# A change to a kernel

A Trainium2 kernel in Tile for eight cores. Each change is traced through the code before it is run; then its result is given, and at the end why.

## The inputs

From the reference program:

~~~python
kernel_name = 'mk_xattn_seq_d1_seqx_r4_17b4b7'
~~~

The reference program's inputs, by name, type and shape, before any split over the cores:

~~~text
x: bfloat16 [8, 512, 320]
ctx_2048: bfloat16 [8, 512, 512]
fside_S_0: bfloat16 [512]
L0_xattn_W_q: bfloat16 [320, 320]
L0_xattn_W_k: bfloat16 [512, 320]
L0_xattn_W_v: bfloat16 [512, 320]
L0_xattn_W_k_ip: bfloat16 [512, 320]
L0_xattn_W_v_ip: bfloat16 [512, 320]
L0_xattn_W_out: bfloat16 [320, 320]
L0_xattn_b_out: bfloat16 [320]
~~~

## The kernel

This version passes the check below.

~~~python
import numpy as np
import ml_dtypes
import concourse.bass as bass
from concourse import mybir
from contextlib import ExitStack
F32 = mybir.dt.float32
BF = mybir.dt.bfloat16
I32 = mybir.dt.int32
ACT = mybir.ActivationFunctionType
ALU = mybir.AluOpType
AX = mybir.AxisListType
ENG = mybir.EngineType
HEADS = [0, 2, 4, 6, 1, 3, 5, 7, 8, 10, 12, 14, 9, 11, 13, 15, 16, 18, 17, 19]
BLK = [0, 0, 1, 1, 2]
SLOT = [h if h < 8 else (h + 4 if h < 16 else h - 8) for h in range(20)]
QORD = [0, 1, 4, 2, 3]
WCH = [0, 2, 1]
TK = [128, 128, 128, 124]
NU = 20
GUARD_STEP = 5
GROUPS = {1: (0,), 2: (1,), 3: (2,), 5: (3, 4), 7: (5, 6), 10: (7, 8, 9), 12: (10, 11), 15: (12, 13, 14), 18: (15, 16, 17)}
BOUND2 = 120.0 ** 2
def input_shard_spec():
    return {
        "x": (("core_a", "core_b", "hbm"), None, None),
        "ctx_2048": (("core_a", "core_b", "hbm"), None, None),
    }
def _const():
    ident = np.eye(128, dtype=np.float32)
    ind = np.zeros((128, 32), np.float32)
    mq = np.zeros((128, 5, 20), np.float32)
    mv = np.zeros((128, 3, 32), np.float32)
    par = np.zeros((128, 5), np.float32)
    one = np.zeros((128, 5), np.float32)
    for p in range(128):
        ind[p, p // 32] = 1.0
        for blk in range(3):
            c = blk * 128 + (p if blk < 2 else p % 64)
            if blk < 2 or p < 64:
                sl = SLOT[c // 16]
                mv[p, blk, 16 + sl if sl < 12 else sl - 12] = 1
        g, odd = p // 32, (p // 16) % 2
        for quad in range(5):
            want = quad % 2 if quad < 4 else (0 if g < 2 else 1)
            par[p, quad] = 1.0 if odd == want else 0.0
            if odd == want:
                mq[p, quad, SLOT[HEADS[quad * 4 + g]]] = 1
            one[p, quad] = 1.0 if (odd != want and p % 16 == 0) else 0.0
    f = np.concatenate([mq.reshape(128, 100), mv.reshape(128, 96), par, one], 1)
    b = np.concatenate([ident, ind], 1)
    return b.astype(ml_dtypes.bfloat16), f.astype(np.float32)
def kernel(tc, ins, outs):
    nc = tc.nc
    with ExitStack() as st:
        _body(tc, nc, ins, outs[0], st)
def _body(tc, nc, ins, out, st):
    x, ctx, fs = ins["x"], ins["ctx_2048"], ins["fside_S_0"]
    Wq, Wk, Wv = ins["L0_xattn_W_q"], ins["L0_xattn_W_k"], ins["L0_xattn_W_v"]
    Wki, Wvi = ins["L0_xattn_W_k_ip"], ins["L0_xattn_W_v_ip"]
    Wo, bo = ins["L0_xattn_W_out"], ins["L0_xattn_b_out"]
    b_np, f_np = _const()
    b_d = nc.inline_tensor(b_np, name="c_ident")
    f_d = nc.inline_tensor(f_np, name="c_masks")
    PS = bass.MemoryType.PSUM
    pe, dve, act, pool = nc.tensor, nc.vector, nc.scalar, nc.gpsimd
    cst = st.enter_context(tc.tile_pool(name="cst", bufs=1))
    wk = st.enter_context(tc.tile_pool(name="wk", bufs=3))
    fw = st.enter_context(tc.tile_pool(name="fw", bufs=2))
    def ct(shape, dt, name):
        return cst.tile(shape, dt, name=name)
    ctx_sb = ct([128, 4, 512], BF, "ctx_sb")
    x_sb = ct([128, 4, 384], BF, "x_sb")
    wq_sb = ct([128, 3, 384], BF, "wq_sb")
    wk_sb = ct([128, 4, 384], BF, "wk_sb")
    wvg_sb = ct([128, 4, 324], BF, "wvg_sb")
    wki_sb = ct([128, 4, 384], BF, "wki_sb")
    wvi_sb = ct([128, 4, 384], BF, "wvi_sb")
    wf_sb = ct([128, 4, 320], BF, "wf_sb")
    fs_sb = ct([128, 4], BF, "fs_sb")
    cb = ct([128, 160], BF, "cb")
    fm = ct([128, 206], F32, "fm")
    ident, ind = cb[:, 0:128], cb[:, 128:160]
    ctxT = ct([128, 4, 512], BF, "ctxT")
    xT = ct([128, 3, 512], BF, "xT")
    qM = ct([128, 4, 5, 128], BF, "qM")
    kM = ct([128, 5, 512], BF, "kM")
    sq = ct([128, 2, 5, 512], BF, "sq")
    R = ct([128, 20, 128], BF, "R")
    W = ct([128, 5, 128], BF, "W")
    M = ct([128, 4, 512], BF, "M")
    VG = ct([128, 4, 20, 32], BF, "VG")
    E21 = ct([128, 32], BF, "E21")
    ones = ct([128, 128], BF, "ones")
    warm = ct([128, 512], BF, "warm")
    kbd = ct([128, 5, 20, 4], BF, "kbd")
    vbd = ct([128, 3, 32, 4], BF, "vbd")
    ipkv = ct([128, 2, 3, 4], F32, "ipkv")
    ipsq = ct([128, 4, 4], BF, "ipsq")
    ipr = ct([128, 4], F32, "ipr")
    fs32 = ct([128, 4], F32, "fs32")
    gm = ct([128, 8], F32, "gm")
    okb = ct([128, 2], BF, "okb")
    cnt = ct([1, 4], F32, "cnt")
    flag = ct([1, 1], I32, "flag")
    zp = ct([128, 4, 512], BF, "zprev")
    Fs = [ct([128, 512], BF, "F%d" % i) for i in range(2)]
    def r4(w):
        return w.rearrange("(k p) c -> p k c", p=128)
    sy, sc_ = nc.sync, nc.scalar
    act.preload_act_table_set("natural_log_exp_and_others")
    sy.dma_start(cb[:], b_d[:, :])
    sy.dma_start(ctx_sb[:, 0, :], ctx[0, 0:128, :])
    sy.dma_start(ctx_sb[:, 1, :], ctx[0, 128:256, :])
    sy.dma_start(ctx_sb[:, 2:4, :], r4(ctx[0, 256:512, :]))
    pool.dma_start(fm[:], f_d[:, :])
    sy.dma_start(x_sb[:, :, 0:320], r4(x[0]))
    sy.dma_start(wk_sb[:, :, 0:320], r4(Wk[:, :]))
    sy.dma_start(wq_sb[:, 0:2, 0:320], r4(Wq[0:256, :]))
    sy.dma_start(wq_sb[0:64, 2, 0:320], Wq[256:320, :])
    sy.dma_start(wvg_sb[:, :, 0:320], r4(Wv[:, :]))
    dve.memset(warm[:], 0.0)
    pool.memset(x_sb[:, :, 320:384], 0.0)
    pool.memset(wq_sb[64:128, 2, 0:320], 0.0)
    pool.memset(ones[:], 1.0)
    pool.memset(E21[:], 0.0)
    pool.memset(E21[:, 21:22], 1.0)
    pool.memset(VG[:, :, :, 21:32], 0.0)
    pool.memset(VG[:, :, :, 16:17], 1.0)
    pool.memset(wf_sb[:, 1, :], 0.0)
    pool.memset(wf_sb[:, 3, :], 0.0)
    pool.memset(W[:], 0.0)
    Wr = W[:].rearrange("p q (g r) -> p q g r", g=4)
    for quad in range(5):
        for want, gs in (((quad % 2, slice(0, 4)),) if quad < 4 else ((0, slice(0, 2)), (1, slice(2, 4)))):
            r = 16 * (1 - want)
            pool.memset(Wr[:, quad, gs, r:r + 1], -1.0)
    pool.memset(zp[:], 0.0)
    for F in Fs:
        pool.memset(F[:, 240:256], 0.0)
        pool.memset(F[:, 240:241], 1.0)
        pool.memset(F[:, 416:512], 0.0)
    sy.dma_start(wki_sb[:, :, 0:320], r4(Wki[:, :]))
    sy.dma_start(wvi_sb[:, :, 0:320], r4(Wvi[:, :]))
    sy.dma_start(wf_sb[:, 0, :], Wo[0:128, :])
    sy.dma_start(wf_sb[:, 2, :], Wo[128:256, :])
    sy.dma_start(wf_sb[0:64, 1, :], Wo[256:320, :])
    sy.dma_start(wf_sb[112:113, 1, :], bo[:].rearrange("(o c) -> o c", o=1))
    sy.dma_start(fs_sb[:], fs[:].rearrange("(k p) -> p k", p=128))
    for w in (wk_sb, wq_sb, wki_sb, wvi_sb):
        pool.tensor_copy(w[:, :, 320:384], w[:, :, 256:320])
    yp = st.enter_context(tc.tile_pool(name="yp", bufs=3, space=PS))
    op = st.enter_context(tc.tile_pool(name="op", bufs=1, space=PS))
    evs = [0]
    def evac(o, i):
        evs[0] += 1
        (dve.tensor_copy if evs[0] % 2 else act.copy)(o, i)
    def k_mm(blk, t):
        for kc in range(4):
            pe.matmul(t[:], wk_sb[:, kc, blk * 128:(blk + 1) * 128], ctxT[:, kc, :], start=kc == 0, stop=kc == 3)
    def q_mm(blk, t):
        for kc in range(3):
            pe.matmul(t[:], wq_sb[:, kc, blk * 128:(blk + 1) * 128], xT[:, kc, :], start=kc == 0, stop=kc == 2)
    def k_of(blk, t, engs, mm=True):
        if mm:
            k_mm(blk, t)
        for q, e in zip([q for q in range(5) if BLK[q] == blk], engs):
            p, o = fm[:, 196 + q:197 + q], fm[:, 201 + q:202 + q]
            if e is dve:
                dve.tensor_scalar(kM[:, q, :], t[:], p, o, ALU.mult, ALU.add)
            else:
                act.activation(kM[:, q, :], t[:], ACT.Identity, bias=o, scale=p)
            pool.tensor_tensor(sq[:, 0, q, :], kM[:, q, :], kM[:, q, :], ALU.mult)
    def q_of(blk, t, engs):
        q_mm(blk, t)
        tv = t[:].rearrange("p (b s) -> p b s", b=4)
        for q, e in zip([q for q in range(5) if BLK[q] == blk], engs):
            p = fm[:, 196 + q:197 + q]
            if e is dve:
                dve.tensor_scalar(qM[:, :, q, :], tv, p, None, ALU.mult)
            else:
                act.mul(qM[:, :, q, :], tv, p)
            sv = sq[:, 1, q, :].rearrange("p (b s) -> p b s", b=4)
            pool.tensor_tensor(sv, qM[:, :, q, :], qM[:, :, q, :], ALU.mult)
    def ytile(shape, dt=F32):
        return yp.tile(shape, dt, name="y", tag="y")
    def gram(j):
        n = 128 * (j + 1)
        t = ytile([128, 512])
        for ec in range(4):
            pe.matmul(t[:, :n], ctxT[:, ec, j * 128:(j + 1) * 128], ctxT[:, ec, 0:n], start=ec == 0, stop=ec == 3)
        def diag():
            (act.copy if j == 1 else dve.tensor_copy)(M[:, j, n - 128:n], t[:, n - 128:n])
        def off():
            if j:
                act.mul(M[:, j, 0:n - 128], t[:, 0:n - 128], 2.0)
        return diag, off
    def ipnorm_a():
        dve.tensor_tensor(ipsq[:], ctxT[:, :, 508:512], ctxT[:, :, 508:512], ALU.mult)
        dve.tensor_copy(wvg_sb[:, :, 320:324], ctxT[:, :, 508:512])
    def ipnorm_b():
        t = ytile([128, 4])
        for ec in range(4):
            pe.matmul(t[:], ones[:], ipsq[:, ec, :], start=ec == 0, stop=ec == 3)
        dve.tensor_scalar(ipr[:], t[:], 1e-24, float(2.0 ** 20), ALU.max, ALU.mult)
    def ipnorm_c():
        act.activation(ipr[:], ipr[:], ACT.Ln)
        act.activation(ipr[:], ipr[:], ACT.Exp, scale=-0.5)
    def ipnorm_d():
        dve.tensor_scalar(ipr[:], ipr[:], 1024.0, None, ALU.mult)
    def vg(tb):
        t = ytile([128, 324])
        for ec in range(4):
            pe.matmul(t[:], ctxT[:, ec, tb * 128:(tb + 1) * 128], wvg_sb[:, ec, :], start=ec == 0, stop=ec == 3)
        act.copy(VG[:, tb, 0:16, 0:16].rearrange("p (b a g) d -> p b a g d", b=2, a=2),
                 t[:, 0:256].rearrange("p (b g a d) -> p b a g d", b=2, g=4, a=2))
        act.copy(VG[:, tb, 16:20, 0:16].rearrange("p (a g) d -> p a g d", a=2),
                 t[:, 256:320].rearrange("p (g a d) -> p a g d", g=2, a=2))
        dve.tensor_tensor(VG[:, tb, :, 17:21], t[:, 320:324].unsqueeze(1).broadcast_to([128, 20, 4]),
                          ipr[:].unsqueeze(1).broadcast_to([128, 20, 4]), ALU.mult)
    def ipw_a():
        dve.tensor_copy(fs32[:], fs_sb[:])
        t = ytile([128, 2, 3, 4])
        for z, w in enumerate((wki_sb, wvi_sb)):
            for blk in range(3):
                for ec in range(4):
                    pe.matmul(t[:, z, blk, :], w[:, ec, blk * 128:blk * 128 + 128], ctxT[:, ec, 508:512],
                              start=ec == 0, stop=ec == 3)
        act.copy(ipkv[:], t[:])
        for z, blk in enumerate(BLK):
            pool.tensor_tensor(kbd[:, z, :, :], fm[:, z * 20:z * 20 + 20].unsqueeze(2).broadcast_to([128, 20, 4]),
                               ipkv[:, 0, blk, :].unsqueeze(1).broadcast_to([128, 20, 4]), ALU.mult)
        for blk in range(3):
            off = 100 + blk * 32
            pool.tensor_tensor(vbd[:, blk, :, :], fm[:, off:off + 32].unsqueeze(2).broadcast_to([128, 32, 4]),
                               ipkv[:, 1, blk, :].unsqueeze(1).broadcast_to([128, 32, 4]), ALU.mult)
    def ipw_b():
        t = ytile([128, 320])
        for kc in range(3):
            pe.matmul(t[:], vbd[:, kc, :, :].rearrange("p u n -> p (u n)"), wf_sb[:, WCH[kc], :], start=kc == 0, stop=kc == 2)
        act.copy(wf_sb[0:32, 3, :], t[0:32, :])
        act.copy(wf_sb[64:112, 1, :], t[64:112, :])
    P, Z = {}, {}
    def stiles():
        return [sp.tile([128, 2, 512], F32, name="S%d" % i, tag="S%d" % i) for i in range(2)]
    def scores_at(kq_, qq_, pt):
        S = stiles()
        for tb in range(4):
            for g in range(4):
                pe.matmul(S[g // 2][:, g % 2, tb * 128:(tb + 1) * 128], kq_(32 * g, tb), qq_(32 * g),
                          start=True, stop=True, tile_position=(32 * g, 0))
        for hf in range(2):
            act.activation(pt[:, 2 * hf:2 * hf + 2, :, :].rearrange("p g t s -> p g (t s)"), S[hf][:], ACT.Exp, scale=0.25)
    def sq_of(u):
        return u // 5, QORD[u % 5]
    def scores(u):
        sb, quad = sq_of(u)
        if u not in P:
            P[u] = wk.tile([128, 4, 4, 128], BF, name="P", tag="P", bufs=6)
        scores_at(lambda r, tb: kM[r:r + 32, quad, tb * 128:(tb + 1) * 128], lambda r: qM[r:r + 32, sb, quad, :], P[u])
    def Y_at(p, z, i, parts=1):
        m = TK[i]
        w = 4 // parts
        zv = z[:m, i, :].rearrange("p (g s) -> p g s", g=4)
        for c in range(0, 4, w):
            y = ytile([128, w, 128])
            for j in range(i, 4):
                k = TK[j]
                pe.matmul(y[:m, :, :], M[:k, j, i * 128:i * 128 + m], p[:k, c:c + w, j, :], start=j == i, stop=j == 3)
            dve.tensor_tensor(zv[:, c:c + w, :], y[:m, :, :], p[:m, c:c + w, i, :], ALU.mult)
    def zadd(z, a, b, e):
        m = TK[b]
        e.tensor_tensor(z[:m, a, :], z[:m, a, :], z[:m, b, :], ALU.add)
    def Y(u, i, parts=1):
        if u not in Z:
            Z[u] = wk.tile([128, 4, 512], BF, name="Z", tag="Z", bufs=5)
        Y_at(P[u], Z[u], i, parts)
    def outp_mm(o, p, z, v, zs):
        for j in range(4):
            k = TK[j]
            for g in range(4):
                pe.matmul(o[32 * g:32 * g + 32, :], v(k, j, g), p[:k, g, j, :],
                          start=j == 0, stop=False, tile_position=(0, 32 * g))
        for j in zs:
            for g in range(4):
                pe.matmul(o[32 * g:32 * g + 32, :], E21[:], z[:, j, g * 128:(g + 1) * 128],
                          start=False, stop=j == zs[-1], tile_position=(0, 32 * g))
    def outp_at(p, z, v, r, zs):
        o = op.tile([128, 128], F32, name="O", tag="O")
        outp_mm(o, p, z, v, zs)
        act.copy(r, o[:])
    def rix(sb, quad):
        if sb == 0:
            return QORD.index(quad)
        return sb * 5 + (quad if sb < 3 else QORD.index(quad))
    def outp(us):
        n = len(us)
        o = op.tile([128, n, 128], F32, name="O", tag="O")
        lo = min(rix(*sq_of(u)) for u in us)
        for u in us:
            sb, quad = sq_of(u)
            outp_mm(o[:, rix(sb, quad) - lo, :], P[u], Z[u], lambda k, j, g: VG[:k, j, quad * 4 + g, :], (0, 2))
        act.copy(R[:, lo:lo + n, :], o[:])
    fin = {}
    U4 = "p (u n) -> p u n"
    def bc(a, n):
        return a.unsqueeze(2).broadcast_to([128, a.shape[1], n])
    def fin0(sb):
        d = fin[sb] = {}
        n = d["n"] = 20 if sb < 3 else 12
        t = ytile([128, 20, 32], BF)
        for quad in QORD if sb < 3 else QORD[0:3]:
            b, a = divmod(quad, 2)
            if quad < 4:
                dst = t[:, b * 12:b * 12 + 8, :].rearrange("p (g a) r -> p a g r", a=2)[:, a]
            else:
                dst = t[:, 8:12, :].rearrange("p (g a) r -> p a g r", a=2)
            pe.transpose(dst, R[:, rix(sb, quad), :], ident)
        T = d["T"] = fw.tile([128, 20, 32], BF, name="Tt", tag="Tt")
        act.copy(T[:, 0:n, :], t[:, 0:n, :])
        d["sc"] = fw.tile([128, 8, 20], F32, name="sc", tag="sc")
        d["big"] = fw.tile([128, 4, 20, 4], F32, name="big", tag="big")
    def fin0b(sb):
        d = fin[sb]
        i = ytile([128, 80])
        for quad in range(5):
            pe.matmul(i[:], qM[:, sb, quad, :], kbd[:, quad, :, :].rearrange("p u n -> p (u n)"),
                      start=quad == 0, stop=quad == 4)
        ips = d["ips"] = fw.tile([128, 80], F32, name="ips", tag="ips")
        act.copy(ips[:], i[:])
    def sl(sb):
        d = fin[sb]
        n = d["n"]
        return d, n, [d["sc"][:, i, 0:n] for i in range(8)], [d["big"][:, i, 0:n, :] for i in range(4)]
    def fin1(sb):
        d, n, (rden, n2, r, w, mx, sm, rs, rd2), _ = sl(sb)
        T, F = d["T"], Fs[sb % 2]
        dve.reciprocal(rden, T[:, 0:n, 16])
        dve.tensor_tensor(n2, T[:, 0:n, 21], rden, ALU.mult)
        dve.tensor_tensor(n2, n2, rden, ALU.mult)
        dve.tensor_scalar(n2, n2, 1e-24, float(2.0 ** 20), ALU.max, ALU.mult)
        pool.tensor_tensor(F[:, 0:192].rearrange(U4, u=12), T[:, 0:12, 0:16], bc(rden[:, 0:12], 16), ALU.mult)
        if n > 12:
            pool.tensor_tensor(F[:, 256:384].rearrange(U4, u=8), T[:, 12:20, 0:16], bc(rden[:, 12:20], 16), ALU.mult)
    def fin1b(sb):
        d, n, (rden, n2, r, w, mx, sm, rs, rd2), _ = sl(sb)
        act.activation(r, n2, ACT.Ln)
        act.activation(r, r, ACT.Exp, scale=-0.5)
    def fin2(sb):
        fin2x(sb, dve)
        fin2y(sb)
    def fin2x(sb, e):
        d, n, (rden, n2, r, w, mx, sm, rs, rd2), (sem, f1, ee, _) = sl(sb)
        if e is dve:
            dve.scalar_tensor_tensor(w, r, 2048.0, rden, ALU.mult, ALU.mult)
        else:
            e.tensor_tensor(w, r, rden, ALU.mult)
            e.tensor_scalar(w, w, 2048.0, None, ALU.mult)
        e.tensor_tensor(sem, d["T"][:, 0:n, 17:21], bc(w, 4), ALU.mult)
        e.tensor_scalar(sem, sem, 2.0, -2.0, ALU.min, ALU.max)
        e.tensor_tensor(f1, sem, d["ips"][:, 0:4 * n].rearrange(U4, u=n), ALU.add)
    def fin2y(sb):
        d, n, (rden, n2, r, w, mx, sm, rs, rd2), (sem, f1, ee, _) = sl(sb)
        dve.tensor_reduce(mx, f1, AX.X, ALU.max)
        dve.tensor_tensor(f1, f1, bc(mx, 4), ALU.subtract)
    def fin2b(sb):
        d, n, (rden, n2, r, w, mx, sm, rs, rd2), (sem, f1, ee, _) = sl(sb)
        act.activation(ee, f1, ACT.Exp, scale=0.25)
    def fin3(sb):
        d, n, (rden, n2, r, w, mx, sm, rs, rd2), (sem, f1, ee, pr) = sl(sb)
        F = Fs[sb % 2]
        dve.tensor_reduce(sm, ee, AX.X, ALU.add)
        dve.reciprocal(rs, sm)
        dve.scalar_tensor_tensor(F[:, 192:240].rearrange(U4, u=12), ee[:, 0:12, :], fs32[:, sb:sb + 1],
                                 bc(rs[:, 0:12], 4), ALU.mult, ALU.mult)
        if n > 12:
            dve.scalar_tensor_tensor(F[:, 384:416].rearrange(U4, u=8), ee[:, 12:20, :], fs32[:, sb:sb + 1],
                                     bc(rs[:, 12:20], 4), ALU.mult, ALU.mult)
    def fin4(sb, chunks=(0, 1, 2, 3)):
        F = Fs[sb % 2]
        t = ytile([128, 4, 128], BF)
        for i, c in enumerate(chunks):
            pe.transpose(t[:, i, :], F[:, c * 128:(c + 1) * 128], ident)
        FT = fw.tile([128, 4, 128], BF, name="FT", tag="FT")
        act.copy(FT[:, 0:len(chunks), :], t[:, 0:len(chunks), :])
        return FT
    def outmm(o, FT, chunks, start, stop):
        for i, c in enumerate(chunks):
            pe.matmul(o[:], FT[:, i, :], wf_sb[:, c, :], start=start and i == 0, stop=stop and i == len(chunks) - 1)
    def addx(o, sb):
        for kc in range(3):
            w = 128 if kc < 2 else 64
            pe.matmul(o[:, kc * 128:kc * 128 + w], xT[:, kc, sb * 128:(sb + 1) * 128], ident[:, 0:w], start=False, stop=False)
    def fin5(sb):
        o = ytile([128, 320])
        mine = fw.tile([128, 320], BF, name="mine", tag="mine")
        if sb < 2:
            outmm(o, fin[sb]["FT"], range(4), True, True)
            dve.tensor_tensor(mine[:], o[:], x_sb[:, sb, 0:320], ALU.add)
        else:
            outmm(o, fin[sb]["FT"], (0, 1, 2), True, False)
            addx(o, sb)
            pe.matmul(o[:], fin[sb]["FT"][:, 3, :], wf_sb[:, 3, :], start=False, stop=True)
            act.copy(mine[:], o[:])
        send(sb, mine)
    def send(sb, mine):
        ev = fw.tile([128, 8, 320], BF, name="ev", tag="ev")
        with tc.collective(replica_groups=[list(range(8))], shared_outs=[ev[:]], sems=1) as cc:
            (recv,) = cc.sems
            inc = cc.remote_dma_broadcast_einops(ev[:], mine[:], remote_sem=recv, repeat="R p f -> S p R f")
            cc.wait_inc(recv, inc, acquire=[ev[:]])
        nc.sync.dma_start(out[:, sb * 128:(sb + 1) * 128, :].rearrange("r p c -> p r c"), ev[:])
    def keep_warm(n):
        t = ytile([128, 512])
        for _ in range(n):
            pe.matmul(t[:], warm[:, 0:128], warm[:], start=True, stop=True)
    def last():
        a, b = NU - 2, NU - 1
        F = Fs[1]
        t4 = sp.tile([128, 8, 32], F32, name="S0", tag="S0")
        o = sp.tile([128, 320], F32, name="S1", tag="S1")
        tz = op.tile([128, 8], F32, name="O", tag="O")
        def tv(u):
            return t4[:].rearrange("p (g a) r -> p a g r", a=2)[:, 0 if u == a else 1]
        def pv(u):
            for g in range(4):
                for j in range(4):
                    k = TK[j]
                    pe.matmul(tv(u)[:, g, 0:21], P[u][:k, g, j, :], VG[:k, j, sq_of(u)[1] * 4 + g, 0:21],
                              start=u == a and g == 0 and j == 0, stop=u == b and g == 3 and j == 3)
        def zr(u, j):
            k = TK[j]
            for g in range(4):
                h = 2 * g + (0 if u == a else 1)
                pe.matmul(tz[:, h:h + 1], Z[u][:k, j, g * 128:(g + 1) * 128], ones[:k, 0:1],
                          start=u == a and j == 0 and g == 0, stop=u == b and j == 0 and g == 3)
        fin2x(3, pool)
        Y(b, 3)
        Y(b, 2)
        pv(a)
        for j in range(4):
            zr(a, j)
        fin[2]["FT"] = fin4(2)
        pv(b)
        Y(b, 1)
        fin2y(3)
        fin2b(3)
        l = fw.tile([128, 8, 8], F32, name="l", tag="l")
        lb = fw.tile([128, 4, 8, 4], F32, name="lb", tag="lb")
        rden, rd2, n2, r, mx, sm, rs = [l[:, i, :] for i in range(7)]
        g2, sem, f1, ee = [lb[:, i] for i in range(4)]
        zr(b, 3)
        zr(b, 2)
        fin5(2)
        dve.reciprocal(rden, t4[:, :, 16])
        dve.tensor_tensor(rd2, rden, rden, ALU.mult)
        dve.scalar_tensor_tensor(g2, t4[:, :, 17:21], 2048.0, bc(rden, 4), ALU.mult, ALU.mult)
        dve.tensor_tensor(F[:, 256:384].rearrange(U4, u=8), t4[:, :, 0:16], bc(rden, 16), ALU.mult)
        fin3(3)
        Y(b, 0, 2)
        zr(b, 1)
        zr(b, 0)
        dve.tensor_tensor(n2, tz[:], rd2, ALU.mult)
        dve.tensor_scalar(n2, n2, 1e-24, float(2.0 ** 20), ALU.max, ALU.mult)
        act.activation(r, n2, ACT.Ln)
        act.activation(r, r, ACT.Exp, scale=-0.5)
        FT = fin4(3, (2, 0, 1))
        keep_warm(3)
        outmm(o, FT, (2, 0, 1), True, False)
        addx(o, 3)
        keep_warm(2)
        dve.tensor_tensor(sem, g2, bc(r, 4), ALU.mult)
        dve.tensor_scalar(sem, sem, 2.0, -2.0, ALU.min, ALU.max)
        dve.tensor_tensor(f1, sem, fin[3]["ips"][:, 48:80].rearrange(U4, u=8), ALU.add)
        dve.tensor_reduce(mx, f1, AX.X, ALU.max)
        dve.tensor_tensor(f1, f1, bc(mx, 4), ALU.subtract)
        act.activation(ee, f1, ACT.Exp, scale=0.25)
        dve.tensor_reduce(sm, ee, AX.X, ALU.add)
        dve.reciprocal(rs, sm)
        dve.scalar_tensor_tensor(F[:, 384:416].rearrange(U4, u=8), ee, fs32[:, 3:4], bc(rs, 4), ALU.mult, ALU.mult)
        FT = fin4(3, (3,))
        outmm(o, FT, (3,), False, True)
        mine = fw.tile([128, 320], BF, name="mine", tag="mine")
        act.copy(mine[:], o[:])
        send(3, mine)
    def guard_norms(z, part):
        t = ytile([128, 512])
        for g in range(4):
            pe.matmul(t[32 * g:32 * g + 32, :], ind, sq[:, z, g if part == 0 else 4, :], start=True, stop=True,
                      tile_position=(0, 32 * g))
        dve.tensor_reduce(gm[:, part * 2 + z:part * 2 + z + 1], t[:], AX.X, ALU.max)
    def guard_ok():
        for part in range(2):
            dve.tensor_tensor(gm[:, 4 + part:5 + part], gm[:, 2 * part:2 * part + 1], gm[:, 2 * part + 1:2 * part + 2], ALU.mult)
        dve.tensor_scalar(okb[:], gm[:, 4:6], BOUND2, None, ALU.is_le)
    def guard_flag():
        t = ytile([32, 2])
        pe.matmul(t[:], ones[:, 0:32], okb[:], start=True, stop=True, tile_position=(0, 0))
        dve.tensor_reduce(cnt[:, 0:1], t[0:1, :], AX.X, ALU.add)
        dve.tensor_scalar(flag[:], cnt[:, 0:1], 255.5, None, ALU.is_lt)
    def fallback():
        mx = ct([128, 4], F32, "mx")
        pt = ct([128, 4, 4, 128], BF, "ptmp")
        zt = ct([128, 4, 512], BF, "ztmp")
        k1 = ct([128, 512], BF, "k1")
        q1 = ct([128, 128], BF, "q1")
        w1 = ct([128, 128], BF, "w1")
        v1 = ct([128, 4, 4, 32], BF, "v1")
        r1 = ct([128, 128], BF, "r1")
        g = GUARD_STEP
        fl = "p o s -> p (o s)"
        with tc.For_i(0, 5, 1) as qd:
            dve.tensor_copy(k1[:], kM[:, bass.ds(qd, 1), :].rearrange(fl))
            with tc.For_i(0, 4, 1) as sb:
                cur = qM[:, bass.ds(sb, 1), bass.ds(qd, 1), :].rearrange("p b o s -> p (b o s)")
                dve.tensor_copy(q1[:], cur)
                S = stiles()
                for r in range(4):
                    pe.matmul(S[r // 2][:, r % 2, 0:508], q1[32 * r:32 * r + 32, :], k1[32 * r:32 * r + 32, 0:508],
                              start=True, stop=True, tile_position=(32 * r, 0))
                for r in range(2):
                    dve.tensor_reduce(mx[:, 2 * r:2 * r + 2], S[r][:, :, 0:508], AX.X, ALU.max)
                dve.tensor_tensor(w1[:].rearrange("p (g r) -> p g r", g=4),
                                  W[:, bass.ds(qd, 1), :].rearrange("p o (g r) -> p (o g) r", g=4),
                                  mx[:].unsqueeze(2).broadcast_to([128, 4, 32]), ALU.mult)
                t = ytile([128, 128], BF)
                pe.transpose(t[:], w1[:], ident)
                dve.tensor_tensor(cur, q1[:], t[:], ALU.add)
        with tc.For_i(0, g + 2, 1) as u:
            qd = u % 5
            dve.tensor_copy(k1[:], kM[:, bass.ds(qd, 1), :].rearrange(fl))
            dve.tensor_copy(q1[:], qM[:].rearrange("p b q s -> p (b q) s")[:, bass.ds(u, 1), :].rearrange(fl))
            dve.tensor_copy(v1[:], VG[:, :, bass.ds(qd * 4, 4), :])
            scores_at(lambda r, tb: k1[r:r + 32, tb * 128:(tb + 1) * 128], lambda r: q1[r:r + 32, :], pt)
            for i in range(4):
                Y_at(pt, zt, i)
            zadd(zt, 0, 1, dve)
            zadd(zt, 2, 3, dve)
            outp_at(pt, zt, lambda k, j, g: v1[:k, j, g, :], r1[:], (0, 2))
            dve.tensor_copy(R[:, bass.ds(u, 1), :].rearrange(fl), r1[:])
            dve.tensor_copy(P[g][:], P[g + 1][:])
            dve.tensor_copy(P[g + 1][:], pt[:])
            for i in range(4):
                m = TK[i]
                dve.tensor_copy(Z[g][:m, i, :], zp[:m, i, :])
                dve.tensor_copy(zp[:m, i, :], zt[:m, i, :])
    steps = {u: [[], [], [], [], []] for u in range(NU + 1)}
    steps[1][0] = [lambda: k_of(1, ytile([128, 512]), (dve, act))]
    steps[1][1] = [lambda: q_of(1, ytile([128, 512]), (act, dve))]
    steps[4][1] = [guard_ok]
    steps[2][1] = [ipw_a]
    steps[6][2] = [ipw_b]
    steps[5][0] = [guard_flag]
    for sb in range(3):
        b = 5 * sb + 6
        for ph, sl_, f in ((0, 1, fin0), (1, 1, fin0b), (1, 4, fin1), (1, 0, fin1b), (2, 4, fin2), (2, 0, fin2b),
                           (3, 4, fin3) if sb < 2 else (2, 3, fin3),
                           (3, 1, lambda sb: fin[sb].__setitem__("FT", fin4(sb))), (4, 1, fin5)):
            steps[b + ph][sl_].append(lambda sb=sb, f=f: f(sb))
    def man():
        return tc.manual_schedule(engines={ENG.PE, ENG.Activation, ENG.DVE})
    def step(u):
        if u + 1 < NU:
            scores(u + 1)
        for f in steps[u][4]:
            f()
        for i in range(4):
            Y(u, i)
            if i == 1 and u < NU - 2:
                zadd(Z[u], 0, 1, pool)
            if i == 3 and u < NU - 2:
                zadd(Z[u], 2, 3, pool)
            if u == NU - 2:
                if i == 0:
                    outp(GROUPS[u])
                if i == 1:
                    fin0(3)
                if i == 3:
                    fin0b(3)
            for f in steps[u][i]:
                f()
        if u in (2, 3):
            guard_norms(u - 2, 0)
        if u == NU - 2:
            fin1(3)
            fin1b(3)
        elif u in GROUPS:
            outp(GROUPS[u])
        if u in (2, 3):
            guard_norms(u - 2, 1)
    with man():
        with tc.tile_pool(name="pp", bufs=4, space=PS) as pp:
            def ptile(shape, dt):
                return pp.tile(shape, dt, name="pt", tag="pt")
            t = ptile([128, 512], F32)
            for _ in range(5):
                pe.matmul(t[:], warm[:, 0:128], warm[:], start=True, stop=True)
            for tb in range(4):
                t = ptile([128, 4, 128], BF)
                for ec in range(4):
                    pe.transpose(t[:, ec, :], ctx_sb[:, tb, ec * 128:(ec + 1) * 128], ident)
                evac(ctxT[:, :, tb * 128:(tb + 1) * 128], t[:])
            d0, _ = gram(0)
            d0()
            ipnorm_a()
            d1, o1 = gram(1)
            d1()
            o1()
            d2, o2 = gram(2)
            xt = []
            for sb in range(4):
                t = ptile([128, 3, 128], BF)
                for kc in range(3):
                    pe.transpose(t[:, kc, :], x_sb[:, sb, kc * 128:(kc + 1) * 128], ident)
                evac(xT[:, :, sb * 128:(sb + 1) * 128], t[:])
            d2()
            o2()
            ipnorm_b()
            k_of(0, ytile([128, 512]), (dve, dve))
            q_of(0, op.tile([128, 512], F32, name="O", tag="O"), (act, act))
            d3, o3 = gram(3)
        sp = st.enter_context(tc.tile_pool(name="sp", bufs=1, space=PS, reuse_waits="tile"))
        scores(0)
        d3()
        ipnorm_c()
        o3()
        k_of(2, ytile([128, 512]), (dve,))
        q_of(2, ytile([128, 512]), (dve,))
        ipnorm_d()
        vg(0)
        vg(1)
        scores(1)
        Y(0, 0)
        vg(2)
        Y(0, 1)
        zadd(Z[0], 0, 1, pool)
        vg(3)
        Y(0, 2)
        Y(0, 3)
        zadd(Z[0], 2, 3, pool)
        for u in range(1, GUARD_STEP):
            step(u)
        step(GUARD_STEP)
    fv = nc.values_load(flag[0:1, 0:1], engines=[ENG.PE, ENG.Activation, ENG.DVE, ENG.Pool, ENG.SP])
    with tc.If(fv != 0, preferred_fallthrough_block=False):
        fallback()
    with man():
        for u in range(GUARD_STEP + 1, NU - 1):
            step(u)
        last()
~~~

## The check

Each version is built for the chip and then run in the instruction-level simulator with its race detector on. The run must end, and the outputs must be finite and agree with the reference within bounds. A version can fail by a data race, a semaphore race, a deadlock, NaN or inf, wrong values, a read of memory that it has not written, or a refusal by the build. The simulator fills memory that was never written with NaN and refuses most reads of bytes that still belong to an earlier tile. Tile gives a tile its slot at its first write; tiles of one tag take their slots in the order in which the code first writes them, while other ready work may be reordered; a deadlock over slots is found when the kernel is built.

## Change 1, to the kernel above

~~~diff
--- before.py
+++ after.py
@@ -298,7 +298,7 @@
         lo = min(rix(*sq_of(u)) for u in us)
         for u in us:
             sb, quad = sq_of(u)
-            outp_mm(o[:, rix(sb, quad) - lo, :], P[u], Z[u], lambda k, j, g: VG[:k, j, quad * 4 + g, :], (0, 2))
+            outp_mm(o[:, rix(sb, quad) - lo, :], P[u], Z[u], lambda k, j, g: VG[:k, j, quad * 4 + g, :], (0, 2, 3) if u in (1, 2) else (0, 2))
         act.copy(R[:, lo:lo + n, :], o[:])
     fin = {}
     U4 = "p (u n) -> p u n"
@@ -553,9 +553,10 @@
     for sb in range(3):
         b = 5 * sb + 6
         for ph, sl_, f in ((0, 1, fin0), (1, 1, fin0b), (1, 4, fin1), (1, 0, fin1b), (2, 4, fin2), (2, 0, fin2b),
-                           (3, 4, fin3) if sb < 2 else (2, 3, fin3),
-                           (3, 1, lambda sb: fin[sb].__setitem__("FT", fin4(sb))), (4, 1, fin5)):
-            steps[b + ph][sl_].append(lambda sb=sb, f=f: f(sb))
+                           (5, 4, fin3) if sb < 2 else (2, 3, fin3),
+                           (5, 1, lambda sb: fin[sb].__setitem__("FT", fin4(sb))), (6, 1, fin5)):
+            if b + ph <= NU - 2:
+                steps[b + ph][sl_].append(lambda sb=sb, f=f: f(sb))
     def man():
         return tc.manual_schedule(engines={ENG.PE, ENG.Activation, ENG.DVE})
     def step(u):
@@ -567,7 +568,7 @@
             Y(u, i)
             if i == 1 and u < NU - 2:
                 zadd(Z[u], 0, 1, pool)
-            if i == 3 and u < NU - 2:
+            if i == 3 and u < NU - 2 and u not in (1, 2):
                 zadd(Z[u], 2, 3, pool)
             if u == NU - 2:
                 if i == 0:
~~~

### Trace

1. The diff, in order.
   - `outp`: the list `zs` becomes `(0, 2, 3)` for u = 1 and 2. This touches `Z[1]`, `Z[2]`, `E21` and the PSUM tag `O`.
   - `steps`: for sb 0 and 1, `fin3` and `fin4` move from phase 3 to phase 5, and `fin5` from 4 to 6. Entries past step 18 are dropped. This touches tags `sc`, `big`, `FT`, `mine`, `ev`, `y` and the two `Fs` buffers.
   - `step`: `zadd(Z[u], 2, 3, pool)` is skipped for u = 1 and 2.

2. New step numbers. For sb=0, b=6: `fin3` at step 11 slot 4, `fin4` at step 11 slot 1, `fin5` at step 12. For sb=1, b=11: steps 16, 16 and 17. For sb=2, b=16: `fin3` stays at step 18 slot 3, while `fin4` would fall at 21 and `fin5` at 22. The key range ends at 20, so `if b + ph <= NU - 2` avoids a missing key. Does sb=2 lose work? Previously those entries sat at 19 and 20, and `step` runs only to 18; `last()` does them itself with `fin[2]["FT"] = fin4(2)` and `fin5(2)`. Nothing is lost.

3. Is an F buffer overwritten before its delayed transpose? `Fs[0]`: `fin1(0)` writes at step 7, `fin4(0)` reads at step 11, and `fin1(2)` writes at step 17. `Fs[1]`: `fin1(1)` at step 12, `fin4(1)` at step 16, `fin1(3)` at the end of step 18. Each reader precedes the next writer.

4. Do two-slot tags still suffice? `big` of sb=0 is last read at step 11, and the third `big` is first written by `fin2(2)` at step 18. `sc` of sb=0 ends at step 11, with the third written at step 17. `sc` and `big` of sb=1 end at step 16, before sb=3 writes them (step 18's end and `last()`). `FT` lives one step. `mine` and `ev` keep the order sb 0, 1, 2, 3. No slot waits on a later-written reader, so the delay forms no cycle.

5. Order within step 11: slot 4 runs first, so `fin3(0)` fills `F[:, 192:240]` before `fin4(0)` at slot 1 transposes it. `fin0(1)` follows in that slot with its own `y` tile; each `y` tile is drained by its ACT copy. The retiming closes.

6. Sum in the first hunk. For u=1 the pool still adds block 1 into block 0, so blocks 0, 2 and 3 together hold every term once, and `stop=j == zs[-1]` falls on j=3. Arithmetically the replacement is sound, provided block 3 is used only over its valid rows.

7. Which rows of block 3 exist? `TK = [128, 128, 128, 124]`. In `Y_at`, `m = TK[i]` and `zv = z[:m, i, :]...`; for i=3 the DVE writes partitions 0 to 123 only. The former `zadd(z, 2, 3)` also used `m = TK[b]` = 124, so it added 124 rows into block 2, whose 128 rows are all written.

8. Which rows does the new matmul read? In the second loop of `outp_mm` the operands are `E21[:]` and `z[:, j, g * 128:(g + 1) * 128]`, with no `:k` slice. At j=3 that is all 128 partitions, so 124 to 127 of `Z[u][:, 3, :]` enter the contraction. Does `E21` mask them by a zero row? `pool.memset(E21[:, 21:22], 1.0)` sets column 21 on every partition, so those rows carry weight 1; in the other columns 0 times NaN is NaN as well.

9. Could those bytes have been written earlier? Z has `bufs=5` and its first tiles are u=0, 1, 2, so `Z[1]` and `Z[2]` are the first occupants of their slots. The `wk` pool is opened before any work and no SBUF pool closes before it. The only clears near are `pool.memset(zp[:], 0.0)`, which covers another tile, and fallback writes, which come after step 5 and use `:m`. Rows 124 to 127 of block 3 have no writer.

10. First trip: `GROUPS[2] = (1,)`, so at the end of step 2 `outp((1,))` issues four matmuls with j=3, g=0..3, each streaming 128 columns from four unwritten partitions. This holds on any schedule. The unwritten fill is NaN, which would go to PSUM `O`, then `R`, but the read itself comes first. Step 3 repeats it for u=2. In `last()`, `zr` slices `Z[u][:k, j, ...]`, so it does not share the fault.

11. Weighing: the delayed tail stages close on slots, buffers and order. The certain fault is the unsliced read of `Z[1][124:128, 3, :]` in `outp` at step 2, met before the retimed work at step 11. NaN downstream is its consequence. The forecast is a failure by a read of memory never written.

Verdict before the run: it reads memory that it has not written, or goes out of bounds (chance of passing: 3 in 100).

### Result

The version read memory that it had not written, or went out of bounds.

~~~text
concourse.bass_interp.WorkerFailure: Worker process crashed during simulation: 1 (exit code 1), 2 (exit code 1), 3 (exit code 1), 4 (exit code 1), 5 (exit code 1), 6 (exit code 1), 7 (exit code 1), 8 (exit code 1)
Worker 1 raised RuntimeError: Attempt to read data for sbuf tensor Z_434 (id: 46) accessed memory that's partially uninitialized
(The other workers' errors are in this exception's `raised`, and on stderr.)
~~~

## Trying a fix

Steps 8 to 10 found this fault. Worker 1 names Z_434 (id: 46) as partially uninitialized; it is likely Z[1] at step 2, whose block 3 lacks rows 124 to 127. The repair must bound both contraction operands by TK[j]; clearing rows would add writes.

~~~diff
--- before.py
+++ after.py
@@ -283,5 +283,5 @@
         for j in zs:
             for g in range(4):
-                pe.matmul(o[32 * g:32 * g + 32, :], E21[:], z[:, j, g * 128:(g + 1) * 128],
+                pe.matmul(o[32 * g:32 * g + 32, :], E21[:TK[j], :], z[:TK[j], j, g * 128:(g + 1) * 128],
                           start=False, stop=j == zs[-1], tile_position=(0, 32 * g))
     def outp_at(p, z, v, r, zs):
~~~

With TK[3] = 124 the added matmuls read only rows that Y_at wrote, and blocks 0 and 2 keep all 128 rows. The first loop already contracts 124 rows at the same tile positions, so the shape is not new. The stop flag stays on j=3. What remains is a fault in the delayed tail that the crash hid, but its tags, both Fs buffers and the order of sends close by count, so a pass is expected. Chance of passing: 94 in 100.

The patched version passed the check.

The run confirms that the read of unwritten rows is gone and that no second fault stops the version in the simulator; the patched version was not run on a chip. The patch cures the fault: block 3 is contracted over the 124 rows that `Y_at` wrote, and blocks 0 and 2 still over 128. It gives up no part of the change. Bounding the operands was not the only repair, as "must" in the try has it: zeroing rows 124 to 127 of block 3 before the read would also have given right sums. The fallback's `outp_at` is called with `(0, 2)` and never reads block 3 in this matmul, and `zr` in `last()` already slices by `:k`, so no other place needs mending.

## Why change 1 failed

The deciding rule, that a version may not read memory it has not written, comes from the check. Before the change, `outp` passed `(0, 2)`, so block 3 came in only through the row-limited `zadd`, and the unsliced `E21[:]` product met full blocks. A chip would be harmed too: `E21[:, 21:22]` is 1.0 on every partition, so leftover bytes would be added into row 21 of each group of 32 rows of `o`, which `fin1` reads after the transpose as `T[:, 0:n, 21]`, the squared norm.

The trace in hindsight. Steps 7 and 8 decided it, and step 9 ruled out an earlier writer. The result settles that the unwritten rows are refused at the read, before any NaN is reported. The trace named no second fault; its finding that the delayed `fin3`, `fin4` and `fin5` stages close on slots and buffers is borne out, since the patched version keeps them and passed.

To carry over. When a matmul starts to read directly a block that formerly came in through a row-limited add, check that its partition slice takes in no row that nothing has written: here the rows end at `TK[3]` = 124, not at 128.
